# A change to a kernel

A Trainium2 kernel in raw Bass. Each change is traced through the code before it is run; then its result is given, and at the end why.

## The inputs

From the reference program:

~~~python
kernel_name = 'mk_flamingo_gated_d1_seqx_r4_252ca5'
~~~

The reference program's inputs, by name, type and shape:

~~~text
x: float32 [16, 100, 512]
ctx_2048: float32 [16, 361, 512]
g_xattn: float32 [1]
g_ffn: float32 [1]
L0_xattn_Wq: float32 [512, 512]
L0_xattn_Wk: float32 [512, 512]
L0_xattn_Wv: float32 [512, 512]
L0_ffn_router_w: float32 [8, 512]
L0_ffn_w_gate_up: float32 [8, 512, 2048]
L0_ffn_w_down: float32 [8, 1024, 512]
L0_ffn_shared_gate_up: float32 [512, 2048]
L0_ffn_shared_down: float32 [1024, 512]
~~~

## The kernel

This version passes the check below. Parts that the changes do not touch are left out, as marked.

~~~python
from contextlib import ExitStack
import concourse.bass as bass
from concourse import mybir
F32 = mybir.dt.float32
F32R = mybir.dt.float32r
F16 = mybir.dt.float16
I32 = mybir.dt.int32
U32 = mybir.dt.uint32
ALU = mybir.AluOpType
ACT = mybir.ActivationFunctionType
AX = mybir.AxisListType
MULT, ADD, SUB = ALU.mult, ALU.add, ALU.subtract
P = 128
LN_EPS = 1e-5
RMS_EPS = 1e-6
RSQRT_MAGIC = 0x5F3759DF
RSQRT_STEPS = 13
HD = 16
GH = 4
SRC_SLOTS = (-3, 0, 9, 17)
# ... lines 21 to 27 stand in the diff
FQ = 256
KF = FQ // P
SLOTS = 2 * P
NT = SLOTS // P
ROUTE_V = 19
ROUTE_STEPS = 15
class Waits:
    def __init__(self, engine):
        self.engine, self.seen = engine, {}
    def wait_ge(self, sem, value):
        if value > self.seen.get(sem.name, 0):
            self.engine.wait_ge(sem, value)
            self.seen[sem.name] = value
# ... lines 41 to 60 left out
def lay_out(k, nc, stack):
    def sem(name):
        return stack.enter_context(nc.semaphore(name))
    def sb(name, shape, dt, scope=stack):
        return scope.enter_context(nc.sbuf_tensor(name, shape, dt))
    k.bank = [stack.enter_context(nc.psum_tensor(f"bank{i}", [P, 512], F32)) for i in range(8)]
    N, B, D, KD, H = k.N, k.B, k.D, k.KD, k.H
    k.ident32 = sb("ident32", [P, P], F32)
    k.ident16 = sb("ident16", [P, P], F16)
    k.gates = sb("gates", [P, 2], F32)
    k.x_all = sb("x_all", [N, B, D], F32)
    k.ln_raw = sb("ln_raw", [N, B, 6], F32)
    k.ln_mv = sb("ln_mv", [N, B, 2], F32)
    k.ln_var = sb("ln_var", [N, B], F32)
    k.ln_rstd = sb("ln_rstd", [N, B], F32)
    k.ln_tmp = sb("ln_tmp", [N, B], F32)
    arena_r = sb("arena_f32r", [P, 2 * 3 * KD * D + 2 * 2 * KD * P + 32], F32R)
    arena = sb("arena_f32", [P, (5 + 1 + 1 + k.NMT + 1) * D], F32)
    carve_r, carve = carver(arena_r), carver(arena)
    scope = ExitStack()
    with scope:
        def buf(name, shape, dt):
            return sb(name, shape, dt, scope)
# ... lines 84 to 88 left out
        k.square = carve(P, [D], F32)
        k.k_raw = carve(P, [k.NMT, D], F32)
        k.q_raw = carve(N, [D], F32)
        k.sumsq = [buf(f"sumsq{i}", [P, k.NMT + 1, H], F32) for i in range(2)]
        k.rms = [buf(f"rms{i}", [P, k.NMT + 1, H], F32) for i in range(2)]
        k.rms_tmp = buf("rms_tmp", [P, k.NMT + 1, H], F32)
        k.normed = [buf(f"normed{i}", [P, D], F32) for i in range(2)]
        k.k_pack = [buf(f"k_pack{t}", [P, H, k.HROW], F16) for t in range(k.NMT)]
# ... lines 97 to 107 stand in the diff
    carve_r, carve = carver(arena_r), carver(arena)
    def late(name, shape, dt):
        return sb(name, shape, dt)
    k.w_raw = [carve(P, [PART], F32) for _ in range(2)]
    k.w_split = [[[carve_r(P, [PART], F32R) for _ in range(2)] for _ in range(3)]]
    k.xnT = [[carve_r(P, [KD, CW], F32R) for _ in range(2)] for _ in range(2)]
    k.wrT = [carve_r(P, [KD, P], F32R) for _ in range(2)]
    k.rows = [carve(P, [D], F32) for _ in range(4)]
# ... lines 116 to 122 left out
    k.onehot = carve(N, [CT, E], F16)
    k.counted = carve(N, [2, E], F16)
# ... lines 125 to 127 left out
    k.slot = carve(N, [B], I32)
    k.token_id = carve(N, [B], I32)
    k.columns = carve(N, [E], F32)
    k.list_base = carve(N, [E], F32)
    k.before = carve(N, [N], F16)
    k.ones16 = carve(N, [N], F16)
# ... lines 134 to 146 left out
    lay_out_semaphores(k, sem)
def lay_out_semaphores(k, sem):
    k.x_in = [sem(f"x_in{i}") for i in range(4)]
    k.raw_in = [sem(f"raw_in{i}") for i in range(5)]
    k.gates_in, k.router_in, k.lists_cleared, k.table_out, k.x2_out = (
        sem(n) for n in ("gates_in", "router_in", "lists_cleared", "table_out", "x2_out"))
    k.rows_out = [sem(f"rows_out{i}") for i in range(4)]
    k.gates_ready, k.ident32_made, k.ident16_made, k.constants_made = (
        sem(n) for n in ("gates_ready", "ident32_made", "ident16_made", "constants_made"))
    k.w_turned, k.w_high, k.w_low = (sem(n) for n in ("w_turned", "w_high", "w_low"))
# ... lines 157 to 169 stand in the diff
    k.rt_normal, k.rt_turned, k.rt_high, k.rt_low, k.rt_small = (
        sem(n) for n in ("rt_normal", "rt_turned", "rt_high", "rt_low", "rt_small"))
    k.logits_made, k.logits_copied, k.logits_turned, k.gate_tanh, k.ranked, k.xs_made = (
        sem(n) for n in ("logits_made", "logits_copied", "logits_turned", "gate_tanh", "ranked", "xs_made"))
    k.counts_made, k.sweeps_v = (sem(n) for n in ("counts_made", "sweeps_v"))
    k.shared_down, k.x2_made, k.y_cleared = (sem(n) for n in ("shared_down", "x2_made", "y_cleared"))
    k.first = sweep_semaphores(sem, "first", it0=16, u0=4)
    k.again = sweep_semaphores(sem, "again", it0=0, u0=0)
class Sweep:
    pass
def sweep_semaphores(sem, name, it0, u0):
    r = Sweep()
    r.name, r.it0, r.u0 = name, it0, u0
    r.w_in = [sem(f"{name}_w_in{i}") for i in range(4)]
    r.w_high, r.w_low = sem(f"{name}_w_high"), sem(f"{name}_w_low")
    r.gu, r.silu, r.mult = sem(f"{name}_gu"), sem(f"{name}_silu"), sem(f"{name}_mult")
    r.h_high, r.h_low, r.routed_down = (sem(f"{name}_{n}") for n in ("h_high", "h_low", "routed_down"))
    r.ids_in = sem(f"{name}_ids_in")
    r.rows_in = [sem(f"{name}_rows_in{i}") for i in range(4)]
    r.xt_turned, r.xt_high, r.xt_low = (sem(f"{name}_{n}") for n in ("xt_turned", "xt_high", "xt_low"))
    r.residual_in = [sem(f"{name}_residual_in{i}") for i in range(NT)]
    r.y_added = sem(f"{name}_y_added")
    r.y_out = [sem(f"{name}_y_out{i}") for i in range(NT)]
    return r
def windows(k, s):
    return [(it, s - 24 * it) for it in (s // 24 - 1, s // 24, s // 24 + 1) if -2 <= it < k.B]
def unit_at(k, s):
    return (s // 24, s % 24 // 3, s % 3) if 0 <= s < 24 * k.B else None
def turn_order(k):
    order = []
    for s in range(k.first_slot, k.last_slot):
        for it, i in windows(k, s):
# ... lines 202 to 207 stand in the diff
def projection_end(i):
    return (12 * i + 11) * 24 // 84
def taken_slot(i):
    return max(projection_end(i) + 1, PACK_SLOTS[0] + 1) if i == 1 else projection_end(i) + 1
def pe_attention(k):
    PE, w = k.PE, Waits(k.PE)
    w.wait_ge(k.ident32_made, 2)
    for n in range(8):
        pe_turn_weight(k, PE, w, n)
    w.wait_ge(k.w_low, 8)
    w.wait_ge(k.ident16_made, 1)
    for s in range(k.first_slot, k.last_slot):
        if unit_at(k, s + 1):
# ... lines 221 to 223 left out
        for it, i in windows(k, s):
            if it + 2 < k.B:
                for t in range(4):
                    if i == SRC_SLOTS[t]:
                        pe_turn_source(k, PE, w, it + 2, t)
                for n in range(84):
                    if n * 24 // 84 == i:
                        pe_project(k, PE, w, it + 2, n)
            if 0 <= it + 1 < k.B:
                for t in range(4):
# ... lines 234 to 245 stand in the diff
def pe_turn_weight(k, PE, w, n):
    w.wait_ge(k.raw_in[n % 5], 16 * (n // 5 + 1))
    w.wait_ge(k.w_low, n - 5)
    for j in range(k.KD):
        turned = PE.transpose(k.bank[weight_bank(n)][:, P * j:P * j + P], k.raw[n % 5][:, P * j:P * j + P],
                              k.ident32[:])
    turned.then_inc(k.w_turned, 1)
def wait_turn_bank(k, w, name):
    place = k.turn_place[name]
    if place >= 2:
# ... lines 256 to 261 stand in the diff
    rows = k.rows_of(t)
    if t < k.NMT:
        n = 12 + k.NMT * b + t
        src = k.raw[n % 5][0:rows, :]
        w.wait_ge(k.raw_in[n % 5], 16 * (n // 5 + 1))
    else:
        src = k.xn
        w.wait_ge(k.xn_made, b + 1)
    wait_turn_bank(k, w, ("src", b, t))
    bank = k.bank[bank_of_turn(k, ("src", b, t))]
    for j in range(k.KD):
        turned = PE.transpose(bank[:, P * j:P * j + rows], src[:, P * j:P * j + P], k.ident32[0:rows, 0:rows])
    turned.then_inc(k.src_turned, 1)
def pe_project(k, PE, w, b, n):
    i, m = divmod(n, 12)
    t = i // 2
    rows, j, (a, c) = k.rows_of(t), m // 3, PAIR[m % 3]
    place = 7 * b + i
    bank = k.bank[2 + (place + 1) % 2]
    weight = k.wqT[c][:, j] if i == 6 else k.wkvT[c][:, j, 1 - i % 2, :]
    if m == 0:
        w.wait_ge(k.src_low, 4 * b + t + 1)
        if i == 6:
            w.wait_ge(k.w_low, 12)
# ... lines 286 to 292 stand in the diff
    if m == 11:
        product.then_inc(k.projected, 1)
def pe_turn_pack(k, PE, w, b, t, half):
    rows, pack = (P, k.k_pack[t]) if t < k.NMT else (k.N, k.q_pack)
    if b == 0:
        w.wait_ge(k.pack_low_v, t + 1)
    else:
        w.wait_ge(k.pack_low_p, 4 * (b - 1) + t + 1)
    wait_turn_bank(k, w, ("pack", b, t, half))
    pairs = k.H // 4
    psum = turned_pack(k, b, t, half)
    for a in range(pairs):
        pair = pairs * half + a
        turned = PE.transpose(psum[:, a, 0:rows], pack[0:rows, 2 * pair:2 * pair + 2, :].rearrange("p a c -> p (a c)"),
                              k.ident16[0:rows, 0:rows])
    turned.then_inc(k.pack_turned, 1)
def turned_pack(k, b, t, half):
    bank = k.bank[bank_of_turn(k, ("pack", b, t, half))]
    return bank[:].bitcast(F16).rearrange("p (a r) -> p a r", a=k.H // 4)
def pe_scores(k, PE, w, s):
    b, g, t = unit_at(k, s)
    w.wait_ge(k.kt_copied, 8 * b + 8)
    w.wait_ge(k.exped, s - 1)
    for a in range(GH // 2):
        pair = GH // 2 * g + a
# ... lines 318 to 337 stand in the diff
        A.dma_start(k.gates[:, i:i + 1], g.rearrange("(a n) -> a n", a=1).to_broadcast([P, 1])).then_inc(k.gates_in, 16)
    for n in range(8):
        act_weight_high(k, A, w, n)
    w.wait_ge(k.constants_made, k.n_constants)
    for s in range(k.first_slot, k.last_slot):
        if unit_at(k, s):
            act_exp(k, A, w, s)
        if -54 <= s < -50:
            act_weight_high(k, A, w, 8 + s + 54)
        if s == -24:
            w.wait_ge(k.gates_in, 32)
            A.activation(k.gates[:], k.gates[:], ACT.Tanh).then_inc(k.gates_ready, 1)
        for it, i in windows(k, s):
            if it + 2 < k.B:
                for t in range(4):
                    if i == SRC_SLOTS[t] + 1:
                        act_source_high(k, A, w, it + 2, t)
# ... lines 355 to 361 stand in the diff
                for t in range(4):
                    if i == PACK_SLOTS[t] + 1:
                        act_pack_high(k, A, w, it + 1, t)
                    for half in range(2):
                        if i == PACK_T_SLOTS[t][half] + 1:
# ... lines 367 to 373 stand in the diff
        if 355 <= s < 355 + ROUTE_STEPS:
            act_route(k, A, w, 0, s - 355)
        if 355 + ROUTE_STEPS <= s < 355 + ROUTE_STEPS + 2:
            act_part_high(k, k.first, A, w, s - 355 - ROUTE_STEPS)
    return w
def weight_views(k, n):
    bank = k.bank[weight_bank(n)]
    kind, j = divmod(n, 4)
    if kind == 2:
# ... lines 383 to 385 left out
    c0 = k.D // 2 * kind + P // 2 * j
    return src, *(t[:, :, :, c0:c0 + P // 2] for t in k.wkvT)
def act_weight_high(k, A, w, n):
    src, high, _ = weight_views(k, n)
    w.wait_ge(k.w_turned, n + 1)
    A.activation(high, src, ACT.Copy).then_inc(k.w_high, 1)
def source_views(k, b, t):
    rows = k.rows_of(t)
    bank = k.bank[bank_of_turn(k, ("src", b, t))]
    psum = bank[:].rearrange("p (k r) -> p k r", k=k.KD)[:, :, 0:rows]
    return psum, *(s[:, :, 0:rows] for s in k.srcT[t % 2])
def act_source_high(k, A, w, b, t):
    psum, high, _ = source_views(k, b, t)
# ... lines 399 to 402 left out
    A.activation(high, psum, ACT.Copy).then_inc(k.src_high, 1)
def projection_bank(k, b, i):
    return k.bank[2 + (7 * b + i + 1) % 2]
def act_take_heads(k, A, w, b, t):
    i = 2 * t + 1 if t < k.NMT else 6
    rows = k.rows_of(t)
    dst = k.k_raw[0:rows, t, :] if t < k.NMT else k.q_raw
    psum = projection_bank(k, b, i)[0:rows, :]
    n = 4 * b + t
    w.wait_ge(k.projected, 7 * b + i + 1)
    w.wait_ge(k.scaled, n - 3)
# ... lines 414 to 428 stand in the diff
    return k.N, k.q_raw, k.q_pack, (0, HD), 2 * HD
def normed_view(k, t):
    return k.normed[t % 2][0:k.rows_of(t), :].rearrange("p (h d) -> p h d", d=HD)
def act_pack_high(k, A, w, b, t):
    rows, _, pack, (first, second), _ = pack_views(k, t)
    wide = pack[0:rows, :, first:second + HD].rearrange("p h (s d) -> p h s d", d=HD)[:, :, ::(second - first) // HD, :]
    w.wait_ge(k.scaled, 4 * b + t + 1)
    w.wait_ge(k.pack_turned, 8 * (b - 1) + 2 * t + 2)
    A.activation(wide, normed_view(k, t).unsqueeze(2).to_broadcast([rows, k.H, 2, HD]), ACT.Copy).then_inc(k.pack_high, 1)
def act_copy_pack(k, A, w, b, t, half):
    psum = turned_pack(k, b, t, half)
    pairs = slice(k.H // 4 * half, k.H // 4 * (half + 1))
    w.wait_ge(k.pack_turned, 8 * b + 2 * t + half + 1)
    w.wait_ge(k.scored, 24 * (b - 1))
    if t < k.NMT:
        copied = A.activation(k.kT[b % 2][:, pairs, P * t:P * t + P].bitcast(F32), psum.bitcast(F32), ACT.Copy)
    else:
        for z in range(2):
            rows = slice(k.HROW * z, k.HROW * z + k.HROW)
            copied = A.activation(k.qT[b % 2][rows, pairs, k.N * z:k.N * z + k.N].bitcast(F32),
# ... lines 449 to 465 stand in the diff
    V.tensor_copy(k.ident16[:], k.ident32[:]).then_inc(k.ident16_made, 1)
    for n in range(8):
# ... lines 468 to 477 stand in the diff
            if it + 2 < k.B:
                for t in range(4):
                    if i == SRC_SLOTS[t] + 2:
                        dve_source_low(k, V, w, it + 2, t)
                if i == SRC_SLOTS[3] - 2:
# ... lines 483 to 491 stand in the diff
                if it + 2 == 0 and i == RMS_SLOT + 1:
                    for step in range(1, RSQRT_STEPS):
                        w.wait_ge(k.rms_v, step + 1)
                        rsqrt_step(V, k.rms[0][:], k.rms_tmp[:], k.sumsq[0][:], step).then_inc(k.rms_v, 1)
            if 0 <= it + 1 < k.B:
                for t in range(4):
                    if i == PACK_SLOTS[t]:
                        dve_scale(k, V, w, it + 1, t)
                    if it + 1 == 0 and i == PACK_SLOTS[t] + 2:
# ... lines 501 to 507 stand in the diff
            dve_router_zero(k, V, w)
        if s == 354:
            dve_router_low(k, V, w)
        if 355 <= s < 355 + ROUTE_STEPS:
            dve_route(k, V, w, 0, s - 355)
        if 355 + ROUTE_STEPS <= s < 355 + ROUTE_STEPS + 2:
            dve_part_low(k, k.first, V, w, s - 355 - ROUTE_STEPS)
    return w
def rsqrt_step(engine, y, t, x, i):
    if i == 0:
        return engine.tensor_scalar(y.bitcast(I32), x.bitcast(I32), -0.5, float(RSQRT_MAGIC), MULT, ADD)
    if i % 4 == 1:
        return engine.tensor_tensor(t, y, y, MULT)
    if i % 4 == 2:
        return engine.tensor_tensor(t, t, x, MULT)
    if i % 4 == 3:
        return engine.tensor_scalar(t, t, -0.5, 1.5, MULT, ADD)
    return engine.tensor_tensor(y, y, t, MULT)
def dve_weight_low(k, V, w, n):
    src, high, low = weight_views(k, n)
    w.wait_ge(k.w_high, n + 1)
    V.tensor_tensor(low, src, high.bitcast(F32), SUB).then_inc(k.w_low, 1)
def dve_layer_norm(k, V, w, c, x1, step):
# ... lines 531 to 537 stand in the diff
    if step == CT:
        part = slice(CT * c, CT * c + CT)
        w.wait_ge(k.ln_v, 10 * n + 4)
        for b in range(CT * c, CT * c + CT):
            V.bn_aggr(k.ln_mv[:, b, :], k.ln_raw[:, b, :]).then_inc(k.ln_v, 1)
        w.wait_ge(k.ln_v, 10 * n + 8)
        V.tensor_scalar(k.ln_var[:, part], k.ln_mv[:, part, 1], LN_EPS, None, ADD).then_inc(k.ln_v, 1)
        w.wait_ge(k.ln_v, 10 * n + 9)
        rsqrt_step(V, k.ln_rstd[:, part], k.ln_tmp[:, part], k.ln_var[:, part], 0).then_inc(k.ln_v, 1)
def dve_source_low(k, V, w, b, t):
    psum, high, low = source_views(k, b, t)
    w.wait_ge(k.src_high, 4 * b + t + 1)
    V.tensor_tensor(low, psum, high.bitcast(F32), SUB).then_inc(k.src_low, 1)
def dve_normalise_x(k, V, w, b):
# ... lines 552 to 561 stand in the diff
    rows = k.rows_of(t)
    w.wait_ge(k.squared, 4 * b + t + 1)
    if b >= 2:
        w.wait_ge(*rms_done(k, b - 2))
    V.tensor_reduce(k.sumsq[b % 2][0:rows, t, :], k.square[0:rows, :].rearrange("p (h d) -> p h d", d=HD),
                    AX.X, ADD).then_inc(k.summed, 1)
def dve_rms_begin(k, V, w, b):
    s = k.sumsq[b % 2][:]
    before = 0 if b == 0 else 1 + RSQRT_STEPS + 2 * (b - 1)
    w.wait_ge(k.summed, 4 * b + 4)
    V.tensor_scalar(s, s, 1.0 / HD, RMS_EPS, MULT, ADD).then_inc(k.rms_v, 1)
# ... lines 573 to 575 left out
def dve_scale(k, V, w, b, t):
    rows, src, _, _, _ = pack_views(k, t)
    n = 4 * b + t
    w.wait_ge(*rms_done(k, b))
    w.wait_ge(k.raw_copied, n + 1)
    if n >= 6:
        w.wait_ge(k.pack_low_p, n - 5)
    else:
        w.wait_ge(k.pack_low_v, n - 1)
    V.tensor_tensor(normed_view(k, t), src[0:rows].rearrange("p (h d) -> p h d", d=HD),
                    k.rms[b % 2][0:rows, t, :].unsqueeze(2).to_broadcast([rows, k.H, HD]), MULT).then_inc(k.scaled, 1)
# ... lines 587 to 616 stand in the diff
    G.memset(k.ident32[:], 0.0).then_inc(k.ident32_made, 1)
# ... lines 618 to 628 stand in the diff
            if s == -42 + 5 * c + CT:
                pool_layer_norm(k, G, w, c, 0)
        for it, i in windows(k, s):
            if 0 < it + 2 < k.B and i == RMS_SLOT + 1:
                pool_rms(k, G, w, it + 2)
            if 0 < it + 1 < k.B:
                for t in range(4):
                    if i == PACK_SLOTS[t] + 2:
# ... lines 637 to 646 left out
def pool_layer_norm(k, G, w, c, x1):
    n, part = 4 * x1 + c, slice(CT * c, CT * c + CT)
    w.wait_ge(k.ln_v, 10 * n + 10)
    for step in range(1, RSQRT_STEPS):
# ... lines 651 to 654 left out
    for step in range(1, RSQRT_STEPS):
# ... lines 656 to 659 left out
def wait_route_bank(k, w, place):
    if place < 2:
        w.wait_ge(k.squared, 4 * k.B)
# ... lines 663 to 666 left out
    elif i < CT:
        w.wait_ge(k.rt_low, CT * c + i + 1)
    elif i == CT:
# ... lines 670 to 674 left out
def pe_turn_router(k, PE, w):
    bank = route_bank(k, 0)
    w.wait_ge(k.router_in, 16)
    wait_route_bank(k, w, 0)
    for j in range(k.KD):
        turned = PE.transpose(bank[:, P * j:P * j + k.E], k.rows[0][0:k.E, P * j:P * j + P], k.ident32[0:k.E, 0:k.E])
    turned.then_inc(k.router_turned, 1)
    w.wait_ge(k.moe_constants, k.n_moe_constants)
def act_router_high(k, A, w):
    w.wait_ge(k.router_turned, 1)
    w.wait_ge(k.router_zero, 2)
    A.activation(k.wrT[0][:, :, 0:k.E], turned_rows(k, route_bank(k, 0), k.E), ACT.Copy).then_inc(k.router_high, 1)
def dve_router_zero(k, V, w):
    w.wait_ge(k.projected, 7 * k.B)
    w.wait_ge(k.moe_constants, k.n_moe_constants)
    for t in k.wrT:
        V.tensor_copy(t[:], k.rows[1][:].rearrange("p (k c) -> p k c", k=k.KD)).then_inc(k.router_zero, 1)
def dve_router_low(k, V, w):
    w.wait_ge(k.router_high, 1)
    V.tensor_tensor(k.wrT[1][:, :, 0:k.E], turned_rows(k, route_bank(k, 0), k.E),
                    k.wrT[0][:, :, 0:k.E].bitcast(F32), SUB).then_inc(k.router_low, 1)
def pe_route(k, PE, w, c, step):
    place = 1 + 7 * c
    j = step - 1
    if 0 <= j < CT:
        w.wait_ge(k.rt_normal, CT * c + j + 1)
        wait_route_bank(k, w, place + j)
        bank = route_bank(k, place + j)
        for i in range(k.KD):
            turned = PE.transpose(bank[:, P * i:P * i + k.N], k.rows[j][0:k.N, P * i:P * i + P],
                                  k.ident32[0:k.N, 0:k.N])
        turned.then_inc(k.rt_turned, 1)
    if step == CT + 3:
        bank = route_bank(k, place + CT)
# ... lines 709 to 716 left out
    if step == CT + 4:
        bank = route_bank(k, place + CT + 1)
        w.wait_ge(k.logits_copied, c + 1)
        wait_route_bank(k, w, place + CT + 1)
        for i in range(CT):
            turned = PE.transpose(bank[0:k.N, k.E * i:k.E * i + k.E], k.logitsT[:, k.N * i:k.N * i + k.N],
                                  k.ident32[0:k.E, 0:k.E])
        turned.then_inc(k.logits_turned, 1)
    if step == CT + 7:
        bank = route_bank(k, place + CT + 2)
# ... lines 727 to 735 left out
def act_route(k, A, w, c, step):
    place = 1 + 7 * c
    j = step - 2
    if 0 <= j < CT:
        w.wait_ge(k.rt_turned, CT * c + j + 1)
        A.activation(k.xnT[c][0][:, :, k.N * j:k.N * j + k.N], turned_rows(k, route_bank(k, place + j), k.N),
                     ACT.Copy).then_inc(k.rt_high, 1)
    if step == CT + 3:
        w.wait_ge(k.logits_made, c + 1)
        w.wait_ge(k.logits_turned, c)
        A.activation(k.logitsT[:], route_bank(k, place + CT)[0:k.E, 0:k.CW], ACT.Copy).then_inc(k.logits_copied, 1)
# ... lines 747 to 749 left out
def dve_route(k, V, w, c, step):
    b0 = CT * c
    before = ROUTE_V * c
    place = 1 + 7 * c
    if step < CT:
# ... lines 755 to 759 left out
        V.tensor_scalar(k.rows[step][0:k.N, :], k.x_all[:, b, :], k.ln_mv[:, b, 0:1], k.ln_rstd[:, b:b + 1],
                        SUB, MULT).then_inc(k.rt_normal, 1)
    j = step - 3
    if 0 <= j < CT:
        high, low = (t[:, :, k.N * j:k.N * j + k.N] for t in k.xnT[c])
        w.wait_ge(k.rt_high, CT * c + j + 1)
        V.tensor_tensor(low, turned_rows(k, route_bank(k, place + j), k.N), high.bitcast(F32),
                        SUB).then_inc(k.rt_low, 1)
# ... lines 768 to 774 left out
    if step == CT + 6:
# ... lines 776 to 779 left out
        V.tensor_scalar(k.gate[:], k.gate[:], 0.5, 0.5, MULT, ADD).then_inc(k.rt_small, 1)
# ... lines 781 to 783 left out
        V.tensor_tensor(k.gate_rstd[:], k.gate[:], k.ln_rstd[:, b0:b0 + CT], MULT).then_inc(k.rt_small, 1)
        w.wait_ge(k.rt_small, before + 11)
        V.tensor_tensor(k.onehot[:], k.columns[:].unsqueeze(1).to_broadcast([k.N, CT, k.E]),
                        k.expert[:].unsqueeze(2).to_broadcast([k.N, CT, k.E]), ALU.is_equal).then_inc(k.rt_small, 1)
    for j in range(CT):
        if step == CT + 7 + j // 2:
# ... lines 790 to 792 left out
            V.tensor_scalar(k.rows[j][0:k.N, :], k.x_all[:, b, :], k.ln_mv[:, b, 0:1], k.gate_rstd[:, j:j + 1],
                            SUB, MULT).then_inc(k.xs_made, 1)
    if step == CT + 9:
        w.wait_ge(k.rt_small, before + 13)
        V.tensor_reduce(k.chunk_count[:], k.onehot[:].rearrange("n j e -> n e j"), AX.X, ADD).then_inc(k.rt_small, 1)
        w.wait_ge(k.ranked, c + 1)
        V.tensor_tensor(k.place[:], route_bank(k, place + CT + 2)[0:k.N, 0:CT * k.E]
                        .rearrange("n (j e) -> n j e", j=CT),
                        k.list_base[:].unsqueeze(1).to_broadcast([k.N, CT, k.E]), ADD).then_inc(k.rt_small, 1)
        w.wait_ge(k.rt_small, before + 14)
        V.tensor_tensor(k.counted[:, (c + 1) % 2, :], k.chunk_count[:], k.counted[:, c % 2, :],
                        ADD).then_inc(k.rt_small, 1)
        w.wait_ge(k.rt_small, before + 15)
        V.tensor_tensor(k.place[:], k.place[:], k.onehot[:], MULT).then_inc(k.rt_small, 1)
    if step == CT + 10:
        w.wait_ge(k.rt_small, before + 17)
        V.tensor_reduce(k.slot_f[:], k.place[:], AX.X, ADD).then_inc(k.rt_small, 1)
# ... lines 810 to 824 left out
def pool_moe_constants(k, G, w):
    w.wait_ge(k.projected, 7 * k.B)
    w.wait_ge(k.summed, 4 * k.B)
    w.wait_ge(k.scaled, 4 * k.B)
    G.iota(k.token_id[:], [[k.N, k.B]], base=0, channel_multiplier=1).then_inc(k.moe_constants, 1)
# ... lines 830 to 844 left out
def sp_attention(k):
    SP, w = k.SP, Waits(k.SP)
    weights = [(t, j) for t in (k.w_k, k.w_v, k.w_q) for j in range(k.KD)]
    tiles = [(b, t) for b in range(k.B) for t in range(k.NMT)]
    for n in range(12 + len(tiles)):
# ... lines 850 to 857 left out
        else:
            b, t = tiles[n - 12]
            rows = k.rows_of(t)
            SP.dma_start(k.raw[n % 5][0:rows, :], k.ctx[b, P * t:P * t + rows, :]).then_inc(k.raw_in[n % 5], 16)
        for c in {18: (0, 1), 19: (2, 3)}.get(n, ()):
            SP.dma_start(k.x_all[:, CT * c:CT * c + CT, :],
                         k.x[CT * c:CT * c + CT].rearrange("b n d -> n b d")).then_inc(k.x_in[c], 16)
    w.wait_ge(k.projected, 7 * k.B)
    w.wait_ge(k.summed, 4 * k.B)
    w.wait_ge(k.scaled, 4 * k.B)
    for part in range(2):
        sp_load_part(k, k.first, SP, w, part)
    w.wait_ge(k.moe_constants, k.n_moe_constants)
# ... lines 871 to 885 left out
def sp_load_part(k, r, SP, w, part):
    src = part_source(k, r, part)
    w.wait_ge(r.w_low, part - 3)
# ... lines 889 to 894 left out
def act_part_high(k, r, A, w, part):
# ... lines 896 to 899 left out
    A.activation(k.w_split[u % 3][which][0][:], k.w_raw[part % 4][:], ACT.Copy).then_inc(r.w_high, 1)
def dve_part_low(k, r, V, w, part):
    u, which = divmod(part, 3)
    high, low = k.w_split[u % 3][which]
    w.wait_ge(r.w_high, part + 1)
    V.tensor_tensor(low[:], k.w_raw[part % 4][:], high[:].bitcast(F32), SUB).then_inc(r.w_low, 1)
def product_bank(r, it, j, which):
    return which if it < r.it0 else 2 * j + which
def pe_gate_up(k, r, PE, w, it, u, j, which, xs, width):
    bank = k.bank[product_bank(r, it, j, which)]
    weight = [t[:].rearrange("p (k f) -> p k f", k=k.KD) for t in k.w_split[u % 3][which]]
    w.wait_ge(r.w_low, 3 * u + which + 1)
# ... lines 912 to 925 left out
def act_h_high(k, r, A, w, it, j, width):
# ... lines 927 to 929 left out
    elif it >= r.it0 + 2:
        w.wait_ge(r.routed_down, NT * (it - r.it0 - 1))
    A.activation(k.hT[it % 2][0][:, j, 0:width], k.hidden[j][:, 0:width], ACT.Copy).then_inc(r.h_high, 1)
def dve_mult(k, r, V, w, it, j, width):
# ... lines 934 to 936 left out
    V.tensor_tensor(h, k.bank[product_bank(r, it, j, 1)][:, 0:width], h, MULT).then_inc(r.mult, 1)
def dve_h_low(k, r, V, w, it, j, width):
    w.wait_ge(r.h_high, 2 * it + j + 1)
    V.tensor_tensor(k.hT[it % 2][1][:, j, 0:width], k.hidden[j][:, 0:width],
                    k.hT[it % 2][0][:, j, 0:width].bitcast(F32), SUB).then_inc(r.h_low, 1)
def pe_down(k, r, PE, w, it, u, r0, rows, bank, first, last):
    weight = [t[:].rearrange("p (k n) -> p k n", k=KF) for t in k.w_split[u % 3][2]]
    w.wait_ge(r.w_low, 3 * u + 3)
# ... lines 945 to 953 left out
    number = counts[point] if point < 4 else 2
    return [(1 + n // ROUTE_STEPS, n % ROUTE_STEPS) for n in range(first, first + number) if n < 3 * ROUTE_STEPS]
def shared_points(it):
    return 8 * it - 4 if it else 0
def shared_splits(it):
    q, c = divmod(it, 4)
    if q and not c:
        return []
# ... lines 962 to 967 stand in the diff
        w.wait_ge(k.rt_low, CT * c + CT)
        for j in range(KF):
            for which in range(2):
                pe_gate_up(k, r, PE, w, it, q, j, which, [t[:] for t in k.xnT[c]], k.CW)
                for chunk, step in route_at(point):
                    pe_route(k, PE, w, chunk, step)
                point += 1
        if it:
# ... lines 976 to 983 left out
                      stop=True).then_inc(k.counts_made, 1)
def pe_shared_down(k, r, PE, w, it, point):
    for j in range(CT):
        w.wait_ge(k.x2_made, 4 * (it - 1) + j + 1)
        made = pe_down(k, r, PE, w, it, it // 4, k.N * j, k.N, k.bank[4 + j], True, True)
        made.then_inc(k.shared_down, 1)
        for chunk, step in route_at(point + j):
# ... lines 991 to 997 stand in the diff
            for chunk, step in route_at(point):
                act_route(k, A, w, chunk, step)
            act_silu(k, r, A, w, it, j, k.CW)
            for chunk, step in route_at(point + 1):
                act_route(k, A, w, chunk, step)
            act_h_high(k, r, A, w, it, j, k.CW)
            point += 2
# ... lines 1005 to 1013 left out
def act_shared_out(k, A, w, it, point):
    q, c = divmod(it, 4)
    for j in range(CT):
        for chunk, step in route_at(point + j):
            act_route(k, A, w, chunk, step)
    if q == k.NQ - 1:
        w.wait_ge(k.x2_made, 4 * it + 4)
        A.dma_start(k.x2_rows[k.CW * c:k.CW * c + k.CW, :].rearrange("(b n) d -> n b d", n=k.N),
# ... lines 1022 to 1028 stand in the diff
            for chunk, step in route_at(point):
                dve_route(k, V, w, chunk, step)
            for chunk, step in route_at(point + 1):
                dve_route(k, V, w, chunk, step)
            dve_mult(k, r, V, w, it, j, k.CW)
            dve_h_low(k, r, V, w, it, j, k.CW)
            point += 2
        if it:
# ... lines 1037 to 1044 left out
def dve_shared_add(k, V, w, it, point):
    for j in range(CT):
        b = CT * (it % 4) + j
        for chunk, step in route_at(point + j):
# ... lines 1049 to 1052 left out
        V.scalar_tensor_tensor(out=k.x_all[:, b, :], in0=k.bank[4 + j][0:k.N, :], scalar=k.gates[0:k.N, 1:2],
                               in1=k.x_all[:, b, :], op0=MULT, op1=ADD).then_inc(k.x2_made, 1)
def dve_count_sweeps(k, V, w):
    w.wait_ge(k.counts_made, 1)
    V.tensor_reduce(k.sweeps_f[:, 0:1], route_bank(k, 29)[0:1, 0:k.E], AX.X, ALU.max).then_inc(k.sweeps_v, 1)
    w.wait_ge(k.sweeps_v, 1)
    V.tensor_scalar(k.sweep_edges[:], k.sweep_edges[:], k.sweeps_f[:, 0:1], None, ALU.is_lt).then_inc(k.sweeps_v, 1)
    w.wait_ge(k.sweeps_v, 2)
    V.tensor_reduce(k.sweeps_f[:, 1:2], k.sweep_edges[:], AX.X, ADD).then_inc(k.sweeps_v, 1)
    w.wait_ge(k.sweeps_v, 3)
# ... lines 1063 to 1069 stand in the diff
        for chunk, step in route_at(point):
# ... lines 1071 to 1077 stand in the diff
    return 2 + i if e == 0 else 4 + NT * (e % 2) + i
def pe_turn_rows(k, r, PE, w, e, i):
    n = NT * e + i
    w.wait_ge(r.rows_in[n % 4], 16 * (n // 4 + 1))
    if r is k.first and e == 0:
        w.wait_ge(k.rt_small, ROUTE_V * 3 + 15)
        w.wait_ge(k.sweeps_v, 1)
    if r is k.first and e == 1:
        w.wait_ge(k.x2_made, 64)
    w.wait_ge(r.y_added, n - 3)
    bank = k.bank[turned_bank(e, i)]
    for j in range(k.KD):
        turned = PE.transpose(bank[:, P * j:P * j + P], k.rows[n % 4][:, P * j:P * j + P], k.ident32[:])
    turned.then_inc(r.xt_turned, 1)
def act_rows_high(k, r, A, w, e, i):
# ... lines 1093 to 1096 left out
    elif r is k.first:
        w.wait_ge(r.gu, 4 * (12 + e) + 4)
    A.activation(k.xnT[e % 2][0][:, :, P * i:P * i + P], turned_rows(k, k.bank[turned_bank(e, i)], P),
                 ACT.Copy).then_inc(r.xt_high, 1)
def dve_rows_low(k, r, V, w, e, i):
    high, low = (t[:, :, P * i:P * i + P] for t in k.xnT[e % 2])
    w.wait_ge(r.xt_high, NT * e + i + 1)
    V.tensor_tensor(low, turned_rows(k, k.bank[turned_bank(e, i)], P), high.bitcast(F32), SUB).then_inc(r.xt_low, 1)
def act_load_ids(k, r, A, w, index):
    if r is k.first:
        w.wait_ge(k.table_out, 16 * k.B)
        sweep = slice(0, 1)
# ... lines 1109 to 1139 left out
def pe_routed(k, r, PE, w):
    for n in range(k.E * k.NQ):
# ... lines 1142 to 1151 left out
        elif r is k.first:
# ... lines 1153 to 1204 left out
def dve_add_residual(k, r, V, w, e):
    for i in range(NT):
        w.wait_ge(r.routed_down, NT * (4 * e + 3) + i + 1)
        w.wait_ge(r.residual_in[i], 16 * (e + 1))
        V.scalar_tensor_tensor(out=k.y_rows[i][:], in0=k.bank[4 + NT * (e % 2) + i][:], scalar=k.gates[:, 1:2],
                               in1=k.y_rows[i][:], op0=MULT, op1=ADD).then_inc(r.y_added, 1)
# ... lines 1211 to 1219 left out
        w.wait_ge(r.y_out[i], 16 * k.E)
def build_program(nc, x, ctx, g_xattn, g_ffn, w_q, w_k, w_v, w_router, w_gate_up, w_down,
                  w_sh_gate_up, w_sh_down, out):
    k = Kernel()
    k.PE, k.A, k.V, k.G, k.SP = nc.tensor, nc.scalar, nc.vector, nc.gpsimd, nc.sync
    k.x, k.ctx, k.g_xattn, k.g_ffn, k.w_q, k.w_k, k.w_v = x, ctx, g_xattn, g_ffn, w_q, w_k, w_v
    k.w_router, k.w_gate_up, k.w_down = w_router, w_gate_up, w_down
    k.w_sh_gate_up, k.w_sh_down = w_sh_gate_up, w_sh_down
# ... lines 1228 to 1239 stand in the diff
    k.CAP = k.MAX_SWEEPS * SLOTS
    k.gated_rows = nc.dram_tensor("gated_rows", (k.T, k.D), F32).ap()
    k.x2_rows = nc.dram_tensor("x2_rows", (k.T, k.D), F32).ap()
    k.out_rows = out.rearrange("b n d -> (b n) d")
    k.lists = nc.dram_tensor("expert_lists", (k.E * k.CAP, 1), I32).ap()
    stack = ExitStack()
    with stack:
        lay_out(k, nc, stack)
# ... lines 1248 to 1274 left out
def sweep_again(k, nc, index):
# ... lines 1276 to 1303 left out
    for s in [r.w_high, r.w_low, r.gu, r.silu, r.mult, r.h_high, r.h_low, r.routed_down, r.ids_in, r.xt_turned,
# ... lines 1305 to 1310 left out
def kernel(**inputs):
# ... lines 1312 to 1316 left out
    for name in _INS:
        arrays[name] = np.ascontiguousarray(inputs[name])
        args.append(nc.dram_tensor(name, arrays[name].shape, mybir.dt.from_np(arrays[name].dtype),
                                   kind="ExternalInput").ap())
    out = nc.dram_tensor("out", arrays["x"].shape, F32, kind="ExternalOutput").ap()
# ... lines 1322 to 1324 left out
~~~

## The check

Each version is built for the chip and then run in the instruction-level simulator with its race detector on. The run must end, and the outputs must be finite and agree with the reference within bounds. A version can fail by a data race, a semaphore race, a deadlock, NaN or inf, wrong values, a read of memory that it has not written, or a refusal by the build. The simulator fills memory that was never written with NaN and refuses most reads of bytes that still belong to an earlier tile.

## Change 1, to the kernel above

~~~diff
--- before.py
+++ after.py
@@ -21,7 +21,8 @@
 RMS_SLOT = 25
 PACK_SLOTS = (8, 10, 12, 15)
 PACK_T_SLOTS = ((11, 12), (13, 14), (15, 16), (18, 20))
-PV_LAG = 3
+PV_SLOT = 4
+OUT_SLOTS = (15, 27)
 X1_SLOT = 13
 PAIR = ((0, 0), (0, 1), (1, 0))
 CT = 4
@@ -97,11 +98,10 @@
         k.q_pack = buf("q_pack", [N, H, k.HROW], F16)
         k.kT = [buf(f"kT{i}", [P, H // 2, k.NMT * P], F16) for i in range(2)]
         k.qT = [buf(f"qT{i}", [P, H // 2, 2 * N], F16) for i in range(2)]
-        k.v_pack = [buf(f"v_pack{i}", [P, k.NMT, H, k.VW], F16) for i in range(3)]
-        k.probs = [buf(f"probs{i}", [P, 2, GH, N], F32) for i in range(2)]
-        k.probs_hi = [buf(f"probs_hi{i}", [P, 2, GH, P], F16) for i in range(2)]
-        k.probs_lo = [buf(f"probs_lo{i}", [P, 2, GH, P], F16) for i in range(2)]
-        k.heads_out = buf("heads_out", [N, H, k.VW], F32)
+        k.values = [buf(f"values{i}", [P, k.NMT, H, HD + 1], F32) for i in range(3)]
+        k.probs = [buf(f"probs{i}", [P, k.NMT, GH, N], F32) for i in range(2)]
+        k.outT = [buf(f"outT{i}", [P, 4, N], F32) for i in range(2)]
+        k.heads_out = buf("heads_out", [N, H, HD], F32)
         k.inv_sum = buf("inv_sum", [N, H], F32)
     E, CW, NCH, MS = k.E, k.CW, k.NCH, k.MAX_SWEEPS
     PART = KD * FQ
@@ -157,13 +157,13 @@
     k.ln_v, k.ln_p, k.xn_made = (sem(n) for n in ("ln_v", "ln_p", "xn_made"))
     k.src_turned, k.src_high, k.src_low, k.projected = (
         sem(n) for n in ("src_turned", "src_high", "src_low", "projected"))
-    k.v_high, k.v_low, k.raw_copied, k.squared, k.summed = (
-        sem(n) for n in ("v_high", "v_low", "raw_copied", "squared", "summed"))
+    k.v_copied, k.raw_copied, k.squared, k.summed = (
+        sem(n) for n in ("v_copied", "raw_copied", "squared", "summed"))
     k.rms_v, k.rms_p, k.scaled = (sem(n) for n in ("rms_v", "rms_p", "scaled"))
     k.pack_high, k.pack_low_v, k.pack_low_p, k.pack_turned, k.kt_copied = (
         sem(n) for n in ("pack_high", "pack_low_v", "pack_low_p", "pack_turned", "kt_copied"))
-    k.scored, k.exped, k.split_high, k.split_low, k.weighted, k.outs_taken, k.finish_v, k.x1_made = (
-        sem(n) for n in ("scored", "exped", "split_high", "split_low", "weighted", "outs_taken",
+    k.scored, k.exped, k.weighted, k.outs_cleared, k.outs_taken, k.out_turned, k.finish_v, k.x1_made = (
+        sem(n) for n in ("scored", "exped", "weighted", "outs_cleared", "outs_taken", "out_turned",
                          "finish_v", "x1_made"))
     k.moe_constants, k.router_zero, k.router_turned, k.router_high, k.router_low = (
         sem(n) for n in ("moe_constants", "router_zero", "router_turned", "router_high", "router_low"))
@@ -202,6 +202,7 @@
             order += [("src", it + 2, t) for t in range(4) if it + 2 < k.B and i == SRC_SLOTS[t]]
             order += [("pack", it + 1, t, half) for t in range(4) for half in range(2)
                       if 0 <= it + 1 < k.B and i == PACK_T_SLOTS[t][half]]
+            order += [("out", it, z) for z in range(2) if it >= 0 and i == OUT_SLOTS[z]]
     return order, {name: n for n, name in enumerate(order)}
 def bank_of_turn(k, name):
     return (k.turn_place[name] + 1) % 2
@@ -234,12 +235,17 @@
                     for half in range(2):
                         if i == PACK_T_SLOTS[t][half]:
                             pe_turn_pack(k, PE, w, it + 1, t, half)
+            if it >= 0:
+                for z in range(2):
+                    if i == OUT_SLOTS[z]:
+                        pe_turn_outputs(k, PE, w, it, z)
+                for g in range(8):
+                    if i == 3 * g + PV_SLOT:
+                        pe_weighted_values(k, PE, w, it, g)
         if s == 354:
             pe_turn_router(k, PE, w)
         if 355 <= s < 355 + ROUTE_STEPS:
             pe_route(k, PE, w, 0, s - 355)
-        if unit_at(k, s - PV_LAG):
-            pe_weighted_values(k, PE, w, s - PV_LAG)
     return w
 def weight_bank(n):
     return (0, 2, 3, 4, 5, 6)[n % 6] if n < 8 else 4 + n - 8
@@ -256,6 +262,8 @@
         kind, *at = k.turn_names[place - 2]
         if kind == "src":
             w.wait_ge(k.src_low, 4 * at[0] + at[1] + 1)
+        elif kind == "out":
+            w.wait_ge(k.finish_v, 4 * at[0] + 2 * at[1] + 2)
         else:
             w.wait_ge(k.kt_copied, 8 * at[0] + 2 * at[1] + at[2] + 1)
 def pe_turn_source(k, PE, w, b, t):
@@ -286,7 +294,7 @@
         if place >= 2:
             b_, i_ = divmod(place - 2, 7)
             if i_ in (0, 2, 4):
-                w.wait_ge(k.v_low, 3 * b_ + i_ // 2 + 1)
+                w.wait_ge(k.v_copied, 3 * b_ + i_ // 2 + 1)
             else:
                 w.wait_ge(k.squared, 4 * b_ + i_ // 2 + 1)
     product = PE.matmul(bank[0:rows, :], k.srcT[t % 2][a][:, j, 0:rows], weight, start=(m == 0), stop=(m == 11))
@@ -318,20 +326,26 @@
         product = PE.matmul(k.bank[4 + s % 2][:, 2 * k.N * a:2 * k.N * (a + 1)],
                             k.kT[b % 2][:, pair, P * t:P * t + P], k.qT[b % 2][:, pair, :], start=True, stop=True)
     product.then_inc(k.scored, 1)
-def pe_weighted_values(k, PE, w, s):
-    b, g, t = unit_at(k, s)
-    bank, m, i = k.bank[6 + g % 2], k.rows_of(t), s // 2 % 2
-    w.wait_ge(k.split_low, s // 2 + 1)
-    w.wait_ge(k.v_low, 3 * b + 3)
-    w.wait_ge(k.outs_taken, 8 * b + g - 1)
-    for h in range(GH):
-        v = k.v_pack[b % 3][0:m, t, GH * g + h, :]
-        col = k.VW * h
-        PE.matmul(bank[:, col:col + k.VW], k.probs_hi[i][0:m, s % 2, h, :], v,
-                  start=(t == 0 and h == 0), stop=False, skip_group_check=True)
-        product = PE.matmul(bank[:, col:col + HD + 1], k.probs_lo[i][0:m, s % 2, h, :], v[:, 0:HD + 1],
-                            start=False, stop=(t == k.NMT - 1 and h == GH - 1), skip_group_check=True)
+def pe_weighted_values(k, PE, w, b, g):
+    n = 8 * b + g
+    w.wait_ge(k.outs_cleared, 2)
+    w.wait_ge(k.v_copied, 3 * b + 3)
+    w.wait_ge(k.exped, 3 * n + 3)
+    w.wait_ge(k.outs_taken, n - 1)
+    for t in range(k.NMT):
+        m = k.rows_of(t)
+        for h in range(GH):
+            product = PE.matmul(k.bank[6 + g % 2][32 * h:32 * h + HD + 1, 0:k.N],
+                                k.values[b % 3][0:m, t, GH * g + h, :], k.probs[n % 2][0:m, t, h, :],
+                                start=(t == 0), stop=(t == k.NMT - 1))
     product.then_inc(k.weighted, 1)
+def pe_turn_outputs(k, PE, w, b, z):
+    w.wait_ge(k.outs_taken, 8 * b + 4 * z + 4)
+    wait_turn_bank(k, w, ("out", b, z))
+    bank = k.bank[bank_of_turn(k, ("out", b, z))]
+    for j in range(4):
+        turned = PE.transpose(bank[0:k.N, P * j:P * j + P], k.outT[z][:, j, :], k.ident32[:])
+    turned.then_inc(k.out_turned, 1)
 def act_attention(k):
     A, w = k.A, Waits(k.A)
     for i, g in enumerate((k.g_xattn, k.g_ffn)):
@@ -355,7 +369,7 @@
                 for n in range(7):
                     if i == taken_slot(n):
                         if n in (0, 2, 4):
-                            act_value_high(k, A, w, it + 2, n // 2)
+                            act_copy_values(k, A, w, it + 2, n // 2)
                         else:
                             act_take_heads(k, A, w, it + 2, n // 2)
             if 0 <= it + 1 < k.B:
@@ -367,7 +381,7 @@
                             act_copy_pack(k, A, w, it + 1, t, half)
             if it >= 0:
                 for g in range(8):
-                    if i == 3 * g + 2 + PV_LAG + (2 if g < 7 else 1):
+                    if i == 3 * g + PV_SLOT + 1:
                         act_take_outputs(k, A, w, it, g)
         if s == 354:
             act_router_high(k, A, w)
@@ -414,15 +428,12 @@
     A.activation(dst, psum, ACT.Copy).then_inc(k.raw_copied, 1)
     w.wait_ge(k.summed, n)
     A.activation(k.square[0:rows, :], psum, ACT.Square).then_inc(k.squared, 1)
-def value_views(k, b, t):
+def act_copy_values(k, A, w, b, t):
     m = k.rows_of(t)
     psum = projection_bank(k, b, 2 * t)[0:m, :].rearrange("p (h d) -> p h d", d=HD)
-    return psum, k.v_pack[b % 3][0:m, t]
-def act_value_high(k, A, w, b, t):
-    psum, values = value_views(k, b, t)
     w.wait_ge(k.projected, 7 * b + 2 * t + 1)
-    w.wait_ge(k.weighted, 24 * (b - 2))
-    A.activation(values[:, :, 0:HD], psum, ACT.Copy).then_inc(k.v_high, 1)
+    w.wait_ge(k.weighted, 8 * (b - 2))
+    A.activation(k.values[b % 3][0:m, t, :, 0:HD], psum, ACT.Copy).then_inc(k.v_copied, 1)
 def pack_views(k, t):
     if t < k.NMT:
         return k.rows_of(t), k.k_raw[:, t, :], k.k_pack[t], (0, 2 * HD), HD
@@ -449,17 +460,18 @@
                                   psum[rows, :, 0:k.N].bitcast(F32), ACT.Copy)
     copied.then_inc(k.kt_copied, 1)
 def act_exp(k, A, w, s):
+    b, g, t = unit_at(k, s)
+    n = 8 * b + g
     w.wait_ge(k.scored, s + 1)
-    w.wait_ge(k.split_low, s // 2 - 1)
-    A.activation(k.probs[s // 2 % 2][:, s % 2],
+    w.wait_ge(k.weighted, n - 1)
+    A.activation(k.probs[n % 2][:, t],
                  k.bank[4 + s % 2][:, 0:GH * k.N].rearrange("p (h n) -> p h n", h=GH),
                  ACT.Exp, scale=float(HD) ** -0.5).then_inc(k.exped, 1)
 def act_take_outputs(k, A, w, b, g):
-    w.wait_ge(k.weighted, 24 * b + 3 * g + 3)
-    w.wait_ge(k.x1_made, b)
-    A.activation(k.heads_out[:, GH * g:GH * g + GH, :],
-                 k.bank[6 + g % 2][0:k.N, 0:GH * k.VW].rearrange("p (h c) -> p h c", h=GH),
-                 ACT.Copy).then_inc(k.outs_taken, 1)
+    z = g // 4
+    w.wait_ge(k.weighted, 8 * b + g + 1)
+    w.wait_ge(k.out_turned, 2 * b + z - 1)
+    A.activation(k.outT[z][:, g % 4, :], k.bank[6 + g % 2][:, 0:k.N], ACT.Copy).then_inc(k.outs_taken, 1)
 def dve_attention(k):
     V, w = k.V, Waits(k.V)
     w.wait_ge(k.ident32_made, 2)
@@ -468,10 +480,12 @@
         dve_weight_low(k, V, w, n)
     w.wait_ge(k.constants_made, k.n_constants)
     for s in range(k.first_slot, k.last_slot):
-        if unit_at(k, s - 2):
-            dve_split(k, V, w, s)
         if -53 <= s < -49:
             dve_weight_low(k, V, w, 8 + s + 53)
+        if s == -49:
+            w.wait_ge(k.w_low, 12)
+            for bank in k.bank[6:8]:
+                V.memset(bank[:, 0:k.N], 0.0).then_inc(k.outs_cleared, 1)
         for c in range(4):
             dve_layer_norm(k, V, w, c, 0, s + 42 - 5 * c)
         for it, i in windows(k, s):
@@ -483,9 +497,7 @@
                     dve_normalise_x(k, V, w, it + 2)
                 for n in range(7):
                     if i == taken_slot(n) + 1:
-                        if n in (0, 2, 4):
-                            dve_value_low(k, V, w, it + 2, n // 2)
-                        else:
+                        if n not in (0, 2, 4):
                             dve_sum_squares(k, V, w, it + 2, n // 2)
                 if i == RMS_SLOT:
                     dve_rms_begin(k, V, w, it + 2)
@@ -501,7 +513,8 @@
                         w.wait_ge(k.pack_high, t + 1)
                         pack_low(k, V, t).then_inc(k.pack_low_v, 1)
             if it >= 0:
-                dve_finish(k, V, w, it, i - 24 - PV_LAG - 1)
+                for z in range(2):
+                    dve_finish(k, V, w, it, z, i - OUT_SLOTS[z] - 1)
         for c in range(4):
             dve_layer_norm(k, V, w, c, 1, s - 96 * (c + 1) - X1_SLOT)
         if s == 353:
@@ -531,7 +544,7 @@
     n = 4 * x1 + c
     if 0 <= step < CT:
         if x1:
-            w.wait_ge(k.x1_made, CT * c + CT)
+            w.wait_ge(k.x1_made, 2 * (CT * c + CT))
         else:
             w.wait_ge(k.x_in[c], 16)
         V.bn_stats(k.ln_raw[:, CT * c + step, :], k.x_all[:, CT * c + step, :]).then_inc(k.ln_v, 1)
@@ -552,10 +565,6 @@
     w.wait_ge(k.ln_p, 12 * (b // CT + 1))
     w.wait_ge(k.src_turned, 4 * b)
     V.tensor_scalar(k.xn, k.x_all[:, b, :], k.ln_mv[:, b, 0:1], k.ln_rstd[:, b:b + 1], SUB, MULT).then_inc(k.xn_made, 1)
-def dve_value_low(k, V, w, b, t):
-    psum, values = value_views(k, b, t)
-    w.wait_ge(k.v_high, 3 * b + t + 1)
-    V.tensor_tensor(values[:, :, HD + 1:k.VW], psum, values[:, :, 0:HD], SUB).then_inc(k.v_low, 1)
 def rms_done(k, b):
     return (k.rms_v, 1 + RSQRT_STEPS) if b == 0 else (k.rms_p, 12 * b)
 def dve_sum_squares(k, V, w, b, t):
@@ -587,30 +596,22 @@
 def pack_low(k, engine, t):
     rows, _, pack, (first, _), low = pack_views(k, t)
     return engine.tensor_tensor(pack[0:rows, :, low:low + HD], normed_view(k, t), pack[0:rows, :, first:first + HD], SUB)
-def dve_split(k, V, w, s):
-    pair = (s - 2) // 2
-    i = pair % 2
-    high = k.probs_hi[i][:, :, :, 0:k.N]
-    if s % 2 == 0:
-        w.wait_ge(k.exped, 2 * pair + 2)
-        w.wait_ge(k.weighted, 2 * pair - 2)
-        V.tensor_copy(high, k.probs[i][:]).then_inc(k.split_high, 1)
-    else:
-        w.wait_ge(k.split_high, pair + 1)
-        V.tensor_tensor(k.probs_lo[i][:, :, :, 0:k.N], k.probs[i][:], high, SUB).then_inc(k.split_low, 1)
-def dve_finish(k, V, w, b, step):
-    o = k.heads_out[:, :, 0:HD]
-    xb = k.x_all[:, b, :].rearrange("p (h d) -> p h d", d=HD)
+def dve_finish(k, V, w, b, z, step):
+    n = 2 * b + z
+    heads = slice(16 * z, 16 * z + 16)
+    turned = k.bank[bank_of_turn(k, ("out", b, z))][0:k.N, :].rearrange("n (h c) -> n h c", c=32)
+    o = k.heads_out[:, heads, :]
+    xb = k.x_all[:, b, :].rearrange("p (h d) -> p h d", d=HD)[:, heads, :]
     if step == 0:
-        w.wait_ge(k.outs_taken, 8 * b + 8)
+        w.wait_ge(k.out_turned, n + 1)
+        V.reciprocal(k.inv_sum[:, heads], turned[:, :, HD]).then_inc(k.finish_v, 1)
+        w.wait_ge(k.finish_v, 2 * n + 1)
+        w.wait_ge(k.x1_made, n - 1)
+        V.tensor_tensor(o, turned[:, :, 0:HD], k.inv_sum[:, heads].unsqueeze(2).to_broadcast([k.N, 16, HD]),
+                        MULT).then_inc(k.finish_v, 1)
+    if step == 1:
         w.wait_ge(k.gates_ready, 1)
-        V.reciprocal(k.inv_sum[:], k.heads_out[:, :, HD]).then_inc(k.finish_v, 1)
-        V.tensor_tensor(o, o, k.heads_out[:, :, HD + 1:k.VW], ADD).then_inc(k.finish_v, 1)
-    if step == 1:
-        w.wait_ge(k.finish_v, 3 * b + 2)
-        V.tensor_tensor(o, o, k.inv_sum[:].unsqueeze(2).to_broadcast([k.N, k.H, HD]), MULT).then_inc(k.finish_v, 1)
-    if step == 2:
-        w.wait_ge(k.finish_v, 3 * b + 3)
+        w.wait_ge(k.finish_v, 2 * n + 2)
         V.scalar_tensor_tensor(out=xb, in0=o, scalar=k.gates[0:k.N, 0:1], in1=xb, op0=MULT, op1=ADD).then_inc(k.x1_made, 1)
 def pool_attention(k):
     G, w = k.G, Waits(k.G)
@@ -618,11 +619,11 @@
     w.wait_ge(k.ident32_made, 1)
     G.affine_select(out=k.ident32[:], in_=k.ident32[:], compare_op=ALU.not_equal, fill=1.0, base=0,
                     pattern=[[-1, P]], channel_multiplier=1).then_inc(k.ident32_made, 1)
-    for t in k.v_pack:
+    for t in k.values:
         G.memset(t[:, :, :, HD:HD + 1], 1.0).then_inc(k.constants_made, 1)
     for t in k.sumsq:
         G.memset(t[:], 1.0).then_inc(k.constants_made, 1)
-    for t in k.k_pack + [k.q_pack] + k.qT + k.probs_hi + k.probs_lo:
+    for t in k.k_pack + [k.q_pack] + k.qT:
         G.memset(t[:].bitcast(F32), 0.0).then_inc(k.constants_made, 1)
     for s in range(k.first_slot, k.last_slot):
         for c in range(4):
@@ -962,6 +963,7 @@
     return [2 + it - max(0, q)]
 def pe_shared(k, PE, w):
     r = k.first
+    w.wait_ge(k.finish_v, 4 * k.B)
     for it in range(16):
         q, c = divmod(it, 4)
         point = shared_points(it)
@@ -991,7 +993,7 @@
             pe_route(k, PE, w, chunk, step)
 def act_shared(k, A, w):
     r = k.first
-    w.wait_ge(k.x1_made, k.B)
+    w.wait_ge(k.x1_made, 2 * k.B)
     for it in range(16):
         point = shared_points(it)
         for j in range(KF):
@@ -1022,7 +1024,7 @@
                     k.x_all[:, CT * c:CT * c + CT, :]).then_inc(k.x2_out, 16)
 def dve_shared(k, V, w):
     r = k.first
-    w.wait_ge(k.x1_made, k.B)
+    w.wait_ge(k.x1_made, 2 * k.B)
     for it in range(16):
         point = shared_points(it)
         for j in range(KF):
@@ -1063,7 +1065,7 @@
     V.tensor_copy(k.sweeps[:], k.sweeps_f[:, 1:2]).then_inc(k.sweeps_v, 1)
 def pool_shared(k, G, w):
     r = k.first
-    w.wait_ge(k.x1_made, k.B)
+    w.wait_ge(k.x1_made, 2 * k.B)
     for t in k.y_rows:
         G.memset(t[:], 0.0).then_inc(k.y_cleared, 1)
     for point in range(shared_points(16)):
@@ -1071,7 +1073,7 @@
             pool_route(k, G, w, chunk, step)
     pool_gather(k, r, G, w, 0)
 def sp_shared(k, SP, w):
-    w.wait_ge(k.x1_made, k.B)
+    w.wait_ge(k.x1_made, 2 * k.B)
     for part in range(2, n_parts(k, k.first)):
         sp_load_part(k, k.first, SP, w, part)
 def turned_bank(e, i):
@@ -1228,12 +1230,12 @@
     k.B, k.N, k.D = x.shape
     k.M = ctx.shape[1]
     k.KD, k.H = k.D // P, k.D // HD
-    k.HROW, k.VW = P // 2, 2 * HD + 1
+    k.HROW = P // 2
     k.NMT = -(-k.M // P)
     k.rows_of = lambda t: min(P, k.M - P * t) if t < k.NMT else k.N
     k.first_slot, k.last_slot = -55, 24 * k.B + 18
     k.turn_names, k.turn_place = turn_order(k)
-    k.n_constants, k.n_moe_constants = 3 + 2 + 4 + 2 + 4, 12
+    k.n_constants, k.n_moe_constants = 3 + 2 + 4 + 2, 12
     k.E, k.F = w_down.shape[0], w_down.shape[1]
     k.T, k.NCH, k.CW, k.NQ = k.B * k.N, k.B // CT, CT * k.N, k.F // FQ
     k.MAX_SWEEPS = -(-k.T // SLOTS)
~~~

### Trace

1. The diff, hunk by hunk.
 - `PV_LAG` becomes `PV_SLOT = 4` and `OUT_SLOTS = (15, 27)`.
 - `v_pack`, the split probabilities and the wide `heads_out` become F32 `values` (3), `probs` (2, now three tiles each), `outT` (2) and a narrow `heads_out`.
 - Semaphores: `v_copied`, `outs_cleared` and `out_turned` come in; `v_high`, `v_low`, `split_high` and `split_low` go.
 - `turn_order`, `pe_attention` and `wait_turn_bank` gain an `out` turn on banks 0/1.
 - `pe_project` waits on `v_copied`.
 - `pe_weighted_values` writes transposed heads at partitions 32h of banks 6/7; `pe_turn_outputs` turns them back.
 - ACT: value copy, exp and output copy change. DVE: memset of banks 6/7, no split, `dve_finish` in two halves.
 - Pool memsets shrink; `n_constants` drops by 4. `x1_made` thresholds double; `pe_shared` waits `finish_v >= 4 * k.B`.

2. Shapes of the new product. `lhsT` is `values[0:m, t, head, :]`, m by 17. `rhs` is `probs[0:m, t, h, :]`, m by N. The result is 17 by N, and the output is `bank[32 * h:32 * h + HD + 1, 0:k.N]`, partitions 0-16, 32-48, 64-80 and 96-112. Each starts at a legal column tile and stays in one 32-partition quadrant. Both operands are F32 in SBUF starting at partition 0. The output is F32 in PSUM.

3. Do the four interleaved groups clear each other? The loop runs t outside and h inside, so four groups are open in one bank, each with `start=(t == 0)`. The Trainium skill's PSUM page makes the zero region bank times written quadrant, and calls groups in different quadrants of one bank independent. Head h owns quadrant h, so `start` for h=1 leaves h=0's bits alone, and t=1 and t=2 add. The old calls passed `skip_group_check=True` and the new ones do not. Each group now has its own start and stop on the same elements. How finely open groups are tracked is not printed, so this stays a residual risk.

4. Are partitions 17-31 of each quadrant defined when ACT copies `bank[:, 0:k.N]`? DVE does `V.memset(bank[:, 0:k.N], 0.0)` on banks 6 and 7 at s=-49, after `w.wait_ge(k.w_low, 12)`. Weight turns used bank 6 (n=5, 10) and bank 7 (n=11). `dve_weight_low` for n=8..11 ran at s=-53..-50, and each low follows its high, so all readers are finished. PE waits `outs_cleared >= 2` before the first product. Inactive partitions keep their data under a matmul, so they stay zero for the run. The identity transpose therefore reads finite numbers only.

5. Probability buffers. Unit s has n = s // 3, and exp writes `probs[n % 2][:, t]`. It waits `weighted >= n - 1`, so product n-2, the previous reader, is complete. Product n waits `exped >= 3n + 3`: 3 for n=0, 33 for n=10, 384 for n=127. Can this lock? Product n is issued at PE slot 3n+4. The exp of unit 3n+6 is the first exp to need it, in ACT slot 3n+6. PE slot 3n+4 issues scores up to unit 3n+5 only, needing `exped` 3n+4, which exp 3n+3 supplies after product n-1. No cycle.

6. Banks 6/7. Product n waits `outs_taken >= n - 1`, so the copy of n-2, same bank parity, is finished. The copy of n waits `weighted >= n + 1`. Copies run at i=5, 8, ..., 26; copy 7 of b is at i=2 of b+1, before copy 0 of b+1 at i=5. The count is in order.

7. `outT[z]`. The copy waits `out_turned >= 2b + z - 1`, which is the turn of (b-1, z): its count is 2(b-1)+z+1. The turn waits `outs_taken >= 8b + 4z + 4`. Slot 15 follows copy g=3 at 14, and slot 27 follows copy g=7 at 26. Each turn sees its four complete columns.

8. Do the turn banks still agree between list and issue? In `turn_order`, one window appends src, pack, then out; PE issues src, projection, pack, then out. At i=15 the order is pack(2,0), out(b,0) in both. Waits two places back, for one middle period: out(b,0)@15 waits pack(1,1), copied by ACT@15; src 3@17 waits out(b,0), finished by DVE@16; pack(3,1)@20 waits src 3, low at DVE@19; out(b,1)@27 waits src 0 low at DVE@23; pack(0,0)@35 waits out(b,1), finished by DVE@28. ACT@15's exp needs scores issued at PE@14. Each wait is on a slot whose work does not need the waiting PE instruction, so this closes without a cycle.

9. Layout after the turn. Column 128j + 32h + d of the turn holds head 16z + 4j + h, element d. The view `"n (h c) -> n h c", c=32` gives 16 heads, with the sum at c=16. `values[..., 16]` is memset to 1.0 by Pool, and ACT waits all constants before writing 0:16. The sum covers rows 0:m only, as do the values. The heads land in the right slice.

10. `dve_finish`, n = 2b+z. The reciprocal brings `finish_v` to 2n+1, the multiply to 2n+2. The multiply waits 2n+1, so the same-engine read after write is ordered, as the Vector page demands. It also waits `x1_made >= n - 1`, releasing that half of `heads_out` from n-2. The add waits 2n+2. The turn bank's next user waits 4b+2z+2 = 2n+2. One PSUM input per instruction. The gate wait moved to step 1, directly before the gate is used.

11. Value buffers. `values[b % 3]` was last read by b-3; the copy waits `weighted >= 8(b-2)`, all of b-3. For b=it+2 that needs product (it-1, 7), issued at i=1 of `it`, while the first copy is at `taken_slot(0)` = 4. The projection bank is released by `v_copied` 3b_+i_//2+1, as ACT is now the bank's only reader.

12. Counts and end. Constants: 3 values, 2 sumsq, 3 k_pack plus 1 q_pack, 2 qT = 11 = 3+2+4+2. `x1_made` ends at 2B. Layer norm of chunk c waits 8c+8; batch 4c+3 finishes at s=96(c+1)+5, before slot 96(c+1)+13. The last turn is at i=27, finished at i=28 and 29, below the limit of 41.

13. Banks 0/1 pass to `pe_gate_up`. The last turns are out(15,0) and out(15,1), one per bank, read by DVE, and `finish_v >= 4 * k.B` covers both. It also implies all ACT copies of banks 6/7, before `pe_shared_down` reuses them. DVE reaches this in `dve_attention` without needing `pe_shared`. Late buffers that replace the scoped ones are mostly left out; the printed shared-phase waits cover all of `x1_made`.

14. Space: `probs_hi` and `probs_lo` go, and `heads_out` halves. The additions are small, so no sum is needed.

15. Weighing: no certain fault is left. The riskiest access is the full-partition ACT copy of banks 6/7, closed by the memset with `outs_cleared` and by the per-quadrant zero region. The open risk is the group check on four interleaved groups. The forecast is a pass.

Verdict before the run: it passes the check (chance of passing: 77 in 100).

### Result

The version passed the check. It also gave the right result on a Trainium2 chip.

## Why change 1 passed

A near version failed with a data race:

~~~text
PsumBankConflict: PSUM bank conflict (core 0): DVE READ(bank0) and the earlier PE WRITE(bank0) both use PSUM bank 0, partitions 0-31, and nothing orders them: the earlier instruction is PE instruction #5155 and engine DVE is only synchronized with PE instructions through #5154.
Prior Instruction I-12514 :  PE Matmult wait:S[first_w_low]>=1 out=[dt.float32@bank0_set:[[512, 128], [1, 400]]] in=[dt.float32r@arena_f32r_set+6144:[[14368, 128], [1, 400]], dt.float32r@arena_f32r_set:[[14368, 128], [1, 128]]] start_tensor_calc=True stop_tensor_calc=False tile_size=(128, 128) tile_position=(0, 0) 
[cut]
~~~

From that version to this one:

~~~diff
--- before.py
+++ after.py
@@ -964,4 +964,5 @@
 def pe_shared(k, PE, w):
     r = k.first
+    w.wait_ge(k.finish_v, 4 * k.B)
     for it in range(16):
         q, c = divmod(it, 4)
~~~

The weak place is the handover of bank 0 from attention to the shared experts. The turn order has 14 turns per batch and 16 batches, so `("out", 15, 1)` is place 223 and `(k.turn_place[name] + 1) % 2` puts it in bank 0. DVE reads that bank at s=388, in the reciprocal and the multiply of `dve_finish`. The first product of `pe_shared` also goes to bank 0, since `product_bank` gives `which` = 0 for `it < r.it0`. No later turn takes the bank, so `wait_turn_bank` never guards this handover.

PE's other printed waits there, `rt_low` at 4 and `w_low` at 1, belong to DVE work in slots 361 and 370 and do not cover slot 388. `w.wait_ge(k.finish_v, 4 * k.B)` asks for 64, which only the last multiply supplies, so both PSUM reads are finished first.

Without that line the message names I-12514, waiting only `S[first_w_low]>=1` and writing 400 columns of bank 0, against a DVE read. The DVE instruction is cut off; it is likely one of those two. The deciding rule is the Trainium skill's: two engines must be semaphore-guarded by PSUM bank and quadrant. The message applies it.

The trace in hindsight. The forecast was right. Step 13 decided it: `finish_v >= 4 * k.B` covers the last turns, one in each of banks 0 and 1, and the near version's run shows the conflict that appears without it. Step 15 ranked the full-partition copy of banks 6/7 as riskiest. Step 3 left open how four interleaved groups are tracked, and step 13 rested in part on left-out late buffers; the pass settles both doubts for this check, and the right result on the chip agrees.

To carry over. When a change gives a PSUM bank a new last reader on another engine, find the next phase's first write to that bank and check that it waits on that reader's completion, since a wait chain between turns stops at the last turn.
